# A change to a kernel

A Trainium2 kernel in Tile. Each change is traced through the code before it is run; then its result is given, and at the end why.

## The inputs

From the reference program:

~~~python
kernel_name = 'mk_seq_preln_d2_jaxref_r8_b5bab5'
~~~

The reference program's inputs, by name, type and shape:

~~~text
L0_attn_seq: float32 [2, 1024, 128]
L0_attn_ln_g: float32 [128]
L0_attn_ln_b: float32 [128]
L0_attn_in_proj_w: float32 [512, 128]
L0_attn_conv_w: float32 [256, 4]
L0_attn_conv_b: float32 [256]
L0_attn_x_proj_w: float32 [40, 256]
L0_attn_dt_proj_w: float32 [256, 8]
L0_attn_dt_proj_b: float32 [256]
L0_attn_A_log: float32 [256, 16]
L0_attn_D: float32 [256]
L0_attn_out_proj_w: float32 [128, 256]
L0_attn_res_scale: float32 []
L0_ffn_gate_W: float32 [128, 8]
L0_ffn_gate_b: float32 [8]
L0_ffn_W1: float32 [8, 128, 256]
L0_ffn_b1: float32 [8, 256]
L0_ffn_W2: float32 [8, 256, 128]
L0_ffn_b2: float32 [8, 128]
L0_ffn_ln_gamma: float32 [128]
L0_ffn_ln_beta: float32 [128]
L1_attn_Wq: float32 [6, 128, 128]
L1_attn_Wk: float32 [6, 128, 128]
L1_attn_bq: float32 [6, 128]
L1_attn_bk: float32 [6, 128]
L1_attn_ln1_w: float32 [6, 128]
L1_attn_ln1_b: float32 [6, 128]
L1_attn_ln2_w: float32 [6, 128]
L1_attn_ln2_b: float32 [6, 128]
L1_attn_ln3_w: float32 [6, 128]
L1_attn_ln3_b: float32 [6, 128]
L1_attn_W1: float32 [6, 512, 128]
L1_attn_b1: float32 [6, 512]
L1_attn_W2: float32 [6, 128, 512]
L1_attn_b2: float32 [6, 128]
L1_ffn_w_gate: float32 [352, 128]
L1_ffn_w_up: float32 [352, 128]
L1_ffn_w_down: float32 [128, 352]
~~~

## The kernel

This version passes the check below. Parts that the changes do not touch are left out, as marked.

~~~python
from contextlib import ExitStack
import concourse.bass as bass
import concourse.tile as tile
from concourse import mybir
from concourse.masks import make_identity
F32 = mybir.dt.float32
BF16 = mybir.dt.bfloat16
AF = mybir.ActivationFunctionType
ALU = mybir.AluOpType
AX = mybir.AxisListType
PSUM = bass.MemoryType.PSUM
P = 128
EPS = 1e-5
B, L, D = 2, 1024, 128
NT = B * L // P
TB = L // P
NS = 16
DI = 256
DTR = 8
KC = 4
NE, HE = 8, 256
NL, NH, DH, FF = 6, 16, 8, 512
DECAY = 16.0
FI = 352
BLK = 16
class Ctx:
    def __init__(self, tc, const):
        self.tc, self.nc = tc, tc.nc
        nc = self.nc
        self.ident = const.tile([P, P], F32, name="ident")
        make_identity(nc, self.ident)
        self.zero = const.tile([P, 1], F32, name="zero")
        nc.gpsimd.memset(self.zero, 0.0)
    def exp_ln_tables(self):
        self.tc.keep_in_program_order(
            self.nc.scalar.preload_act_table_set("natural_log_exp_and_others")
        )
def norm_stats(c, pool, src, n, who):
    nc = c.nc
    st = pool.tile([P, n, 6], F32, tag="ln_st", name=f"st_{who}")
    mv = pool.tile([P, n, 2], F32, tag="ln_mv", name=f"mv_{who}")
# ... lines 42 to 45 left out
    v = pool.tile([P, n], F32, tag="ln_v", name=f"v_{who}")
    nc.vector.tensor_scalar(v, mv[:, :, 1], EPS, None, ALU.add)
    y = pool.tile([P, n], F32, tag="ln_y", name=f"y_{who}")
    nc.scalar.activation(y, v, AF.Ln, bias=c.zero)
    nc.scalar.activation(y, y, AF.Exp, bias=c.zero, scale=-0.5)
    w = pool.tile([P, n], F32, tag="ln_w", name=f"w_{who}")
# ... lines 52 to 54 left out
    r = pool.tile([P, n], F32, tag="ln_r", name=f"r_{who}")
    nc.vector.tensor_mul(r, y, w)
    return mv, r
def norm(c, pool, dst, src, n, who):
    mv, r = norm_stats(c, pool, src, n, who)
    for t in range(n):
        c.nc.vector.tensor_scalar(
            dst[:, t, :], src[:, t, :], mv[:, t, 0:1], r[:, t : t + 1], ALU.subtract, ALU.mult
        )
def norm_affine(c, pool, dst, src, n, gain, shift, who):
    mv, r = norm_stats(c, pool, src, n, who)
    nc = c.nc
    for t in range(n):
        h = pool.tile([P, D], F32, tag="ln_h", name=f"h_{who}_{t}")
        nc.vector.scalar_tensor_tensor(
            h, src[:, t, :], mv[:, t, 0:1], gain, ALU.subtract, ALU.mult
        )
        nc.vector.scalar_tensor_tensor(
            dst[:, t, :], h, r[:, t : t + 1], shift, ALU.mult, ALU.add
        )
def transposed(c, psum, dst, src, n, who):
    nc = c.nc
    for q in range(0, n, 4):
        m = min(4, n - q)
        ps = psum.tile([P, 512], F32, tag="ps", name=f"tp_{who}_{q}")
        for t in range(m):
            nc.tensor.transpose(ps[:, t * P : (t + 1) * P], src[:, q + t, :], c.ident)
        nc.scalar.copy(dst[:, q * P : (q + m) * P], ps[:, : m * P])
def mamba(c, x, w):
    nc, tc = c.nc, c.tc
    NCT = DI // P
    with ExitStack() as ctx:
        wp = ctx.enter_context(tc.tile_pool(name="a_w", bufs=1))
        small = ctx.enter_context(tc.tile_pool(name="a_small", bufs=2))
        big = ctx.enter_context(tc.tile_pool(name="a_big", bufs=1))
        loop = ctx.enter_context(tc.tile_pool(name="a_loop", bufs=2))
        psum = ctx.enter_context(tc.tile_pool(name="a_ps", bufs=2, space=PSUM))
        psbc = ctx.enter_context(tc.tile_pool(name="a_psbc", bufs=3, space=PSUM))
        lng = wp.tile([P, 1], F32, name="lng")
        nc.sync.dma_start(lng, w["ln_g"].unsqueeze(1))
        lnb = wp.tile([P, 1], F32, name="lnb")
        nc.sync.dma_start(lnb, w["ln_b"].unsqueeze(1))
        win = wp.tile([P, 4, D], F32, name="win")
        nc.sync.dma_start(win, w["in_proj_w"].rearrange("(c p) d -> p c d", p=P))
        cw = wp.tile([P, NCT, KC], F32, name="cw")
        nc.sync.dma_start(cw, w["conv_w"].rearrange("(c p) k -> p c k", p=P))
        cb = wp.tile([P, NCT, 1], F32, name="cb")
        nc.sync.dma_start(cb, w["conv_b"].rearrange("(c p o) -> p c o", p=P, o=1))
        xpw = wp.tile([DTR + 2 * NS, DI], F32, name="xpw")
        nc.sync.dma_start(xpw, w["x_proj_w"])
        dtw = wp.tile([P, NCT, DTR], F32, name="dtw")
        nc.sync.dma_start(dtw, w["dt_proj_w"].rearrange("(c p) r -> p c r", p=P))
        dtb = wp.tile([P, NCT, 1], F32, name="dtb")
        nc.sync.dma_start(dtb, w["dt_proj_b"].rearrange("(c p o) -> p c o", p=P, o=1))
        alog = wp.tile([P, NCT, NS], F32, name="alog")
        nc.sync.dma_start(alog, w["A_log"].rearrange("(c p) s -> p c s", p=P))
        dskip = wp.tile([P, NCT, 1], F32, name="dskip")
        nc.sync.dma_start(dskip, w["D"].rearrange("(c p o) -> p c o", p=P, o=1))
        wout = wp.tile([P, NCT, P], F32, name="wout")
        nc.sync.dma_start(wout, w["out_proj_w"].rearrange("d (c e) -> d c e", e=P))
        rs = wp.tile([P, 1], F32, name="rs")
        nc.sync.dma_start(rs, w["res_scale"].partition_broadcast(P))
        winT = wp.tile([P, 4 * P], F32, name="winT")
        transposed(c, psum, winT, win, 4, "win")
        xpT = wp.tile([P, NCT, DTR + 2 * NS], F32, name="xpT")
        ps = psum.tile([P, 512], F32, tag="ps", name="ps_xpw")
# ... lines 121 to 126 left out
        dtwT = wp.tile([DTR, DI], F32, name="dtwT")
        ps = psum.tile([P, 512], F32, tag="ps", name="ps_dtw")
# ... lines 129 to 133 left out
        woutT = wp.tile([P, NCT * P], F32, name="woutT")
        transposed(c, psum, woutT, wout, NCT, "wout")
        na = wp.tile([P, NCT, NS], F32, name="na")
        nc.scalar.activation(na, alog, AF.Exp, bias=c.zero)
        nc.vector.tensor_scalar(na, na, -1.0, None, ALU.mult)
        sel = wp.tile([2 * NS, 2 * NS, P], F32, name="sel")
# ... lines 140 to 142 left out
        s = big.tile([P, NT, D], F32, name="s")
        xnT = [None] * B
        for b in range(B):
            tb = slice(b * TB, (b + 1) * TB)
            norm(c, small, s[:, tb, :], x[:, tb, :], TB, f"a0_{b}")
            xn = big.tile([P, TB, D], F32, tag="xn", name=f"xn_{b}")
            norm(c, small, xn, s[:, tb, :], TB, f"a1_{b}")
            nc.gpsimd.tensor_add(s[:, tb, :], s[:, tb, :], x[:, tb, :])
            xnT[b] = big.tile([P, L], F32, tag="xnT", bufs=2, name=f"xnT_{b}")
            for q in range(0, TB, 4):
                ps = psum.tile([P, 512], F32, tag="ps", name=f"ps_xn_{b}_{q}")
# ... lines 154 to 159 left out
        for b in range(B):
            xp = big.tile([P, NCT, L + KC - 1], F32, tag="xp", name=f"xp_{b}")
            nc.gpsimd.memset(xp[:, :, : KC - 1], 0.0)
            z = big.tile([P, NCT, L], F32, tag="zs", bufs=2, name=f"zs_{b}")
            for k in range(2 * NCT):
                for h in range(L // 512):
                    ps = psum.tile([P, 512], F32, tag="ps", name=f"ps_in_{b}_{k}_{h}")
# ... lines 167 to 182 left out
            xs = big.tile([P, NCT, L], F32, tag="xc", bufs=2, name=f"xc_{b}")
            for k in range(NCT):
                a = loop.tile([P, L], F32, tag="yc", name=f"cv_{b}_{k}")
# ... lines 186 to 196 left out
        for b in range(B):
            dtr = big.tile([DTR, L], F32, tag="dtr", name=f"dtr_{b}")
            bcs = big.tile([2 * NS, L], F32, tag="bc", bufs=2, name=f"bc_{b}")
            for h in range(L // 512):
                hs = slice(h * 512, (h + 1) * 512)
                for dst, lo, hi in ((dtr, 0, DTR), (bcs, DTR, nx)):
                    ps = psum.tile([P, 512], F32, tag="ps", name=f"ps_x_{b}_{h}_{lo}")
# ... lines 204 to 213 left out
            d = big.tile([P, NCT, L], F32, tag="dt", bufs=2, name=f"dt_{b}")
            for k in range(NCT):
                for h in range(L // 512):
                    hs = slice(h * 512, (h + 1) * 512)
                    ps = psum.tile([P, 512], F32, tag="ps", name=f"ps_dt_{b}_{k}_{h}")
# ... lines 219 to 221 left out
                    u = loop.tile([P, 512], F32, tag="sp_u", name=f"u_{b}_{k}_{h}")
                    nc.scalar.activation(u, ps, AF.Abs, bias=dtb[:, k, :])
                    nc.scalar.activation(u, u, AF.Exp, bias=c.zero, scale=-1.0)
                    ww = loop.tile([P, 512], F32, tag="sp_w", name=f"w_{b}_{k}_{h}")
                    nc.vector.tensor_scalar(ww, u, 1.0, None, ALU.add)
                    lg = loop.tile([P, 512], F32, tag="sp_l", name=f"l_{b}_{k}_{h}")
# ... lines 228 to 235 left out
            dx = big.tile([P, NCT, L], F32, tag="dtx", bufs=2, name=f"dtx_{b}")
# ... lines 237 to 243 left out
        for b in range(B):
            for j in range(NS):
                both = []
                for o in (j, NS + j):
                    ps = psbc.tile([P, L], F32, tag="bc", name=f"ps_bc_{b}_{o}")
# ... lines 249 to 254 left out
                for k in range(NCT):
                    da = loop.tile([P, L], F32, tag="da", name=f"da_{b}_{j}_{k}")
# ... lines 257 to 259 left out
                    db = loop.tile([P, L], F32, tag="db", name=f"db_{b}_{j}_{k}")
                    nc.vector.tensor_mul(db, dtx[b][:, k, :], both[0])
                    hh = loop.tile([P, L], F32, tag="hh", name=f"hh_{b}_{j}_{k}")
                    nc.vector.tensor_tensor_scan(hh, da, db, 0.0, ALU.mult, ALU.add)
                    yc = loop.tile([P, L], F32, tag="yc", name=f"yc_{b}_{j}_{k}")
# ... lines 265 to 268 left out
            for q in range(0, TB, 4):
                ps = psum.tile([P, 512], F32, tag="ps", name=f"ps_o_{b}_{q}")
# ... lines 271 to 288 left out
def load_moe(c, wp, w):
    nc = c.nc
    t = {}
    t["w1"] = wp.tile([P, NE, HE], F32, name="m_w1")
    nc.gpsimd.dma_start(t["w1"], w["W1"].rearrange("e d h -> d e h"))
    t["w2"] = wp.tile([P, NE, HE // P, D], F32, name="m_w2")
    nc.gpsimd.dma_start(t["w2"], w["W2"].rearrange("e (c p) d -> p e c d", p=P))
    return t
def moe(c, x, w, t):
    nc, tc = c.nc, c.tc
    NHC = HE // P
    with ExitStack() as ctx:
        wp = ctx.enter_context(tc.tile_pool(name="b_w", bufs=1))
        small = ctx.enter_context(tc.tile_pool(name="b_small", bufs=2))
        big = ctx.enter_context(tc.tile_pool(name="b_big", bufs=1))
        loop = ctx.enter_context(tc.tile_pool(name="b_loop", bufs=3))
        psum = ctx.enter_context(tc.tile_pool(name="b_ps", bufs=2, space=PSUM))
        psh = ctx.enter_context(tc.tile_pool(name="b_psh", bufs=2, space=PSUM))
        pso = ctx.enter_context(tc.tile_pool(name="b_pso", bufs=2, space=PSUM))
        gw = wp.tile([P, NE], F32, name="gw")
        nc.sync.dma_start(gw, w["gate_W"])
        gb = wp.tile([P, NE], F32, name="gb")
        nc.sync.dma_start(gb, w["gate_b"].partition_broadcast(P))
        b1n = wp.tile([NE * NHC, P], F32, name="b1n")
        nc.sync.dma_start(b1n, w["b1"].rearrange("e (c p) -> (e c) p", p=P))
        gam = wp.tile([P, D], F32, name="gam")
        nc.sync.dma_start(gam, w["ln_gamma"].partition_broadcast(P))
        bet = wp.tile([P, D], F32, name="bet")
        nc.sync.dma_start(bet, w["ln_beta"].partition_broadcast(P))
        b2d = wp.tile([P, NT, D], F32, name="b2d")
# ... lines 319 to 321 left out
        b1 = wp.tile([P, NE * NHC], F32, name="b1")
        ps = psum.tile([P, 512], F32, tag="ps", name="ps_b1")
        nc.tensor.transpose(ps[:, : NE * NHC], b1n, c.ident[: NE * NHC, : NE * NHC])
        nc.scalar.copy(b1, ps[:, : NE * NHC])
        first = wp.tile([P, NE, NE], F32, name="first")
# ... lines 327 to 336 left out
        u = big.tile([P, NT, D], F32, name="u")
        for q in range(0, NT, 4):
            norm(c, small, u[:, q : q + 4, :], x[:, q : q + 4, :], 4, f"b0_{q}")
        uT = big.tile([P, NT * P], F32, name="uT")
        transposed(c, psum, uT, u, NT, "u")
        ps = psum.tile([P, 512], F32, tag="ps", name="ps_gate")
# ... lines 343 to 346 left out
        g = big.tile([P, NT, NE], F32, name="g")
# ... lines 348 to 352 left out
        gm = big.tile([P, NT], F32, name="gm")
        nc.vector.tensor_reduce(gm, g, AX.X, ALU.max)
        nc.vector.tensor_sub(g, g, gm.unsqueeze(2).to_broadcast([P, NT, NE]))
        nc.scalar.activation(g, g, AF.Exp, bias=c.zero)
# ... lines 357 to 362 left out
        before = big.tile(shape, F32, name="before")
# ... lines 364 to 369 left out
        more = big.tile(shape, F32, name="more")
        nc.vector.tensor_tensor(more, of_f, of_e, ALU.is_gt)
        nc.vector.tensor_add(before, before, more)
        rank = big.tile([P, NT, NE], F32, name="rank")
        nc.vector.tensor_reduce(rank, before, AX.X, ALU.add)
        hot, val = [], []
        for i in range(2):
            o = big.tile([P, NT, NE], F32, name=f"hot_{i}")
            nc.vector.tensor_scalar(o, rank, float(i), None, ALU.is_equal)
            hv = big.tile([P, NT, NE], F32, name=f"hv_{i}")
            nc.vector.tensor_mul(hv, o, g)
            v = big.tile([P, NT], F32, name=f"val_{i}")
# ... lines 382 to 384 left out
        eo = [big.tile([P, NT, D], F32, name=f"eo_{i}") for i in range(2)]
        inT = [uT, big.tile([P, NT * P], F32, name="boostT")]
        for i in range(2):
            ps = psum.tile([P, 512], F32, tag="ps", name=f"ps_hot_{i}")
            nc.tensor.transpose(ps[:, :P], hot[i].rearrange("p t e -> p (t e)"), c.ident)
            hotT = loop.tile([P, P], F32, tag="hotT", name=f"hotT_{i}")
            nc.scalar.copy(hotT, ps[:, :P])
            for q in range(0, NT, 4):
                ps = psum.tile([P, 512], F32, tag="ps", name=f"ps_b2_{i}_{q}")
                nc.tensor.matmul(
# ... lines 395 to 397 left out
                    start=True,
                    stop=True,
                )
                nc.scalar.copy(eo[i][:, q : q + 4, :].rearrange("p t d -> p (t d)"), ps)
            for q in range(0, NT, 4):
                if i == 1:
                    bo = loop.tile([P, 4, D], F32, tag="bo", name=f"bo_{q}")
                    nc.vector.scalar_tensor_tensor(
                        bo, eo[0][:, q : q + 4, :], 0.5, u[:, q : q + 4, :], ALU.mult, ALU.add
                    )
                    transposed(c, psum, inT[1][:, q * P : (q + 4) * P], bo, 4, f"bo_{q}")
                for e in range(NE):
                    hT = loop.tile([P, NHC, 512], F32, tag="hT", name=f"hT_{i}_{q}_{e}")
                    ph = psh.tile([P, NHC, 512], F32, tag="ph", name=f"ph_{i}_{q}_{e}")
                    for k in range(NHC):
                        nc.tensor.matmul(
                            ph[:, k, :],
                            t["w1"][:, e, k * P : (k + 1) * P],
                            inT[i][:, q * P : (q + 4) * P],
                            start=True,
                            stop=True,
                        )
                        nc.scalar.activation(
                            hT[:, k, :],
                            ph[:, k, :],
                            AF.Relu,
                            bias=b1[:, e * NHC + k : e * NHC + k + 1],
                        )
                    po = pso.tile([P, 4, D], F32, tag="po", name=f"po_{i}_{q}_{e}")
                    for m in range(4):
                        for k in range(NHC):
                            nc.tensor.matmul(
                                po[:, m, :],
                                hT[:, k, m * P : (m + 1) * P],
# ... lines 432 to 435 left out
                    for m in range(4):
                        nc.vector.scalar_tensor_tensor(
# ... lines 438 to 440 left out
                            eo[i][:, q + m, :],
                            ALU.mult,
                            ALU.add,
                        )
        for q in range(0, NT, 4):
            for m in range(q, q + 4):
                for i in range(2):
                    nc.vector.scalar_tensor_tensor(
                        u[:, m, :], eo[i][:, m, :], val[i][:, m : m + 1], u[:, m, :],
                        ALU.mult, ALU.add,
                    )
            o = loop.tile([P, 4, D], F32, tag="bo", name=f"fo_{q}")
            norm_affine(c, small, o, u[:, q : q + 4, :], 4, gam, bet, f"b1_{q}")
            nc.gpsimd.tensor_add(x[:, q : q + 4, :], o, x[:, q : q + 4, :])
def load_encoder(c, wp, w):
    nc = c.nc
    t = {}
    for k, n in (("b1", NL * FF // P), ("bq", NL), ("bk", NL)):
        t[k] = wp.tile([n, P], F32, name=f"e_{k}n")
        nc.gpsimd.dma_start(t[k], w[k].rearrange("l (c p) -> (l c) p", p=P))
    return t
LNS = ("ln1_w", "ln1_b", "ln2_w", "ln2_b", "ln3_w", "ln3_b", "b2")
class Encoder:
    NPART, LAG = 3, 6
    ROWS = 9 * DH
    GH = 4
    def __init__(self, c, ctx, x, w, t):
# ... lines 468 to 470 left out
        pool = lambda name, bufs, **kw: ctx.enter_context(tc.tile_pool(name=name, bufs=bufs, **kw))
        self.wp = pool("c_w", 1)
        self.wl = pool("c_wl", 2)
        self.small = pool("c_small", 3)
        self.act = pool("c_act", 2)
        self.parts = pool("c_parts", 1)
        self.ep = pool("c_e", 8)
        self.kp = pool("c_k", 5)
        self.qp = pool("c_q", 2)
        self.loop = pool("c_loop", 2)
        self.dram = pool("c_dram", 2, space=bass.MemoryType.DRAM)
        self.pss = pool("c_pss", 3, space=PSUM)
        self.psa = pool("c_psa", 1, space=PSUM)
        self.scale = float(DH) ** -0.5
        wp = self.wp
        nrel = 2 * L - P
        self.rel = wp.tile([P, nrel], F32, name="rel")
        nc.gpsimd.iota(
            self.rel,
            pattern=[[-1, nrel]],
            base=L - P,
            channel_multiplier=1,
            allow_small_or_imprecise_dtypes=True,
        )
        nc.scalar.activation(self.rel, self.rel, AF.Abs, bias=c.zero)
        nc.scalar.activation(self.rel, self.rel, AF.Exp, bias=c.zero, scale=-1.0 / DECAY)
        nc.vector.tensor_scalar(self.rel, self.rel, float(NH), None, ALU.mult)
        self.cols = {}
        for k in ("b1", "bq", "bk"):
            n = t[k].shape[0]
            ps = self.psum(f"ps_e_{k}")
            nc.tensor.transpose(ps[:, :n], t[k], c.ident[:n, :n])
            self.cols[k] = wp.tile([P, n], F32, name=f"e_{k}")
            nc.scalar.mul(self.cols[k], ps[:, :n], self.scale if k == "bq" else 1.0)
        self.weights = {}
        self.h = [None] * B
        self.r = [None] * B
        self.qk = [None] * B
    def psum(self, name):
        return self.pss.tile([P, L], F32, tag="sc", name=name)
    def layer(self, l):
        if l in self.weights:
            return self.weights[l]
        nc, w, wl = self.nc, self.w, self.wl
        raw = {}
        raw["wqk"] = wl.tile([P, 2, D], F32, tag="e_Wqk", bufs=1, name=f"e_Wqk_{l}")
        for i, k in enumerate(("Wq", "Wk")):
            nc.sync.dma_start(raw["wqk"][:, i, :], w[k][l])
        raw["w1"] = wl.tile([P, FF // P, D], F32, tag="e_W1", bufs=1, name=f"e_W1_{l}")
        nc.sync.dma_start(raw["w1"], w["W1"][l].rearrange("(c p) i -> p c i", p=P))
        raw["w2"] = wl.tile([P, FF // P, P], F32, tag="e_W2", bufs=1, name=f"e_W2_{l}")
        nc.sync.dma_start(raw["w2"], w["W2"][l].rearrange("o (c p) -> o c p", p=P))
        t = {}
        for k in LNS:
            t[k] = wl.tile([P, D], F32, tag=f"e_{k}", name=f"e_{k}_{l}")
            nc.sync.dma_start(t[k], w[k][l].partition_broadcast(P))
        for k, r in raw.items():
            n = r.shape[1]
            t[k] = wl.tile([P, n * P], F32, tag=f"{k}T", name=f"{k}T_{l}")
            ps = self.psum(f"ps_{k}_{l}")
            for i in range(n):
                nc.tensor.transpose(ps[:, i * P : (i + 1) * P], r[:, i, :], self.c.ident)
            nc.scalar.copy(t[k], ps[:, : n * P])
        self.weights[l] = t
        return t
    def hidden(self, b, who):
        h = self.act.tile([P, TB, D + 1], F32, tag=f"x{b}", name=f"h_{who}")
        self.nc.gpsimd.memset(h[:, :, D : D + 1], 1.0)
        return h
    def transposed(self, src, who):
        ps = self.psum(f"tp_{who}")
        for t in range(TB):
            self.nc.tensor.transpose(ps[:, t * P : (t + 1) * P], src[:, t, :D], self.c.ident)
        dst = self.act.tile([P, L], F32, tag="hT", name=f"hT_{who}")
        self.nc.scalar.copy(dst, ps)
        return dst
    def norm(self, dst, src, who, gain=None, shift=None):
        nc, small, c = self.nc, self.small, self.c
        n = TB
        st = small.tile([P, n, 6], F32, tag="ln_st", name=f"st_{who}")
        mv = small.tile([P, n, 2], F32, tag="ln_mv", name=f"mv_{who}")
        for q in range(0, n, 4):
            for t in range(q, q + 4):
                nc.vector.bn_stats(st[:, t, :], src[:, t, :D])
            yield
        for t in range(n):
            nc.vector.bn_aggr(mv[:, t, :], st[:, t, :])
        v = small.tile([P, n], F32, tag="ln_v", name=f"v_{who}")
        nc.vector.tensor_scalar(v, mv[:, :, 1], EPS, None, ALU.add)
        yield
        y = small.tile([P, n], F32, tag="ln_y", name=f"y_{who}")
        nc.scalar.activation(y, v, AF.Ln, bias=c.zero)
        nc.scalar.activation(y, y, AF.Exp, bias=c.zero, scale=-0.5)
        yield
        yield
        r = small.tile([P, n], F32, tag="ln_r", name=f"r_{who}")
        nc.vector.tensor_mul(r, v, y)
        nc.vector.tensor_mul(r, r, y)
        nc.vector.tensor_scalar(r, r, -0.5, 1.5, ALU.mult, ALU.add)
        nc.vector.tensor_mul(r, y, r)
        yield
        shape = [P, n, D]
        nc.vector.tensor_sub(
            dst[:, :, :D], src[:, :, :D], mv[:, :, 0:1].to_broadcast(shape)
        )
        yield
        nc.vector.tensor_mul(dst[:, :, :D], dst[:, :, :D], r.unsqueeze(2).to_broadcast(shape))
        yield
        if gain is not None:
            nc.gpsimd.tensor_mul(
                dst[:, :, :D], dst[:, :, :D], gain.unsqueeze(1).to_broadcast(shape)
            )
            yield
            nc.gpsimd.tensor_add(
                dst[:, :, :D], dst[:, :, :D], shift.unsqueeze(1).to_broadcast(shape)
            )
            yield
            yield
    def project(self, l, b):
        nc = self.nc
        who = f"{l}_{b}"
        tl = self.layer(l)
        yield
        hT = self.transposed(self.h[b], f"h_{who}")
        yield
        yield
        dr = []
        for i, k in enumerate(("bq", "bk")):
            ps = self.psum(f"ps_{k}_{who}")
            for s in range(L // 512):
                ss = slice(s * 512, (s + 1) * 512)
                nc.tensor.matmul(
                    ps[:, ss], tl["wqk"][:, i * P : (i + 1) * P], hT[:, ss], start=True, stop=True
                )
            yield
            o = self.parts.tile([P, L], F32, tag="qk", name=f"{k}_{who}")
            nc.scalar.activation(
                o,
                ps,
                AF.Identity,
                bias=self.cols[k][:, l : l + 1],
                scale=self.scale if i == 0 else 1.0,
            )
            yield
            d = self.dram.tile([self.NPART, P, L], BF16, tag=f"d_{k}", name=f"d_{k}_{who}")
            for j in range(self.NPART):
                part = self.parts.tile([P, L], BF16, tag=f"part{j}", name=f"part_{k}_{who}_{j}")
                nc.gpsimd.tensor_copy(part, o)
                if j < self.NPART - 1:
                    nc.gpsimd.tensor_sub(o, o, part)
                nc.sync.dma_start(d[j], part)
                yield
                yield
            dr.append(d)
        self.qk[b] = {"who": who, "q": dr[0], "k": dr[1], "kt": [], "qt": []}
        self.load_queries(b)
        for g in range(2):
            self.load_keys(b)
        yield
    def load_queries(self, b):
        qk = self.qk[b]
        n = len(qk["qt"])
        q = self.qp.tile([self.ROWS, NH, 2 * P], BF16, tag="q", name=f"q_{qk['who']}_{n}")
        for r in range(9):
            self.nc.sync.dma_start(
                q[r * DH : (r + 1) * DH],
                qk["q"][r // 3, :, n * 2 * P : (n + 1) * 2 * P].rearrange(
                    "(h d) t -> d h t", d=DH
                ),
            )
        qk["qt"].append(q)
    def load_keys(self, b):
        qk = self.qk[b]
        g = len(qk["kt"])
        k = self.kp.tile([self.ROWS, self.GH, L], BF16, tag="k", name=f"k_{qk['who']}_{g}")
        n = self.GH * DH
        for r in range(9):
            self.nc.sync.dma_start(
                k[r * DH : (r + 1) * DH],
                qk["k"][r % 3, g * n : (g + 1) * n, :].rearrange("(h d) t -> d h t", d=DH),
            )
        qk["kt"].append(k)
    def between(self, l, b):
        nc, act = self.nc, self.act
        NF = FF // P
        who = f"{l}_{b}"
        tl = self.layer(l)
        r = self.r[b]
        h1 = act.tile([P, TB, D], F32, tag="h1", bufs=1, name=f"h1_{who}")
        yield from self.norm(h1, r, f"c1_{who}", tl["ln1_w"], tl["ln1_b"])
        h2 = act.tile([P, TB, D], F32, tag="h2", bufs=1, name=f"h2_{who}")
        yield from self.norm(h2, h1, f"c2_{who}", tl["ln2_w"], tl["ln2_b"])
        h2T = self.transposed(h2, f"h2_{who}")
        yield
        h2b = act.tile([P, TB, D], F32, tag="h1", bufs=1, name=f"h2b_{who}")
        nc.gpsimd.tensor_add(h2b, h2, tl["b2"].unsqueeze(1).to_broadcast([P, TB, D]))
        yield
        ff = act.tile([P, NF, L], F32, tag="ff", bufs=1, name=f"ff_{who}")
        for k in range(NF):
            ps = self.psum(f"ps_f1_{who}_{k}")
            for s in range(L // 512):
                ss = slice(s * 512, (s + 1) * 512)
                nc.tensor.matmul(
                    ps[:, ss], tl["w1"][:, k * P : (k + 1) * P], h2T[:, ss], start=True, stop=True
                )
            yield
            nc.scalar.activation(
                ff[:, k, :],
                ps,
                AF.Relu,
                bias=self.cols["b1"][:, l * NF + k : l * NF + k + 1],
            )
            yield
        r3 = act.tile([P, TB, D], F32, tag="h2", bufs=1, name=f"r3_{who}")
        for q in range(0, TB, 4):
            ps = self.psum(f"ps_f2_{who}_{q}")
            for m in range(4):
                for k in range(NF):
                    nc.tensor.matmul(
                        ps[:, m * P : (m + 1) * P],
                        ff[:, k, (q + m) * P : (q + m + 1) * P],
                        tl["w2"][:, k * P : (k + 1) * P],
                        start=k == 0,
                        stop=k == NF - 1,
                    )
                if m == 1:
                    yield
            yield
            nc.vector.tensor_add(
                r3[:, q : q + 4, :].rearrange("p t d -> p (t d)"),
                ps[:, : 4 * P],
                h2b[:, q : q + 4, :].rearrange("p t d -> p (t d)"),
            )
            yield
        hn = self.hidden(b, who)
        yield from self.norm(hn, r3, f"c3_{who}", tl["ln3_w"], tl["ln3_b"])
        self.h[b] = hn
        if l + 1 < NL:
            yield from self.project(l + 1, b)
        else:
            bs = slice(b * TB, (b + 1) * TB)
            nc.gpsimd.tensor_add(self.x[:, bs, :], hn[:, :, :D], self.x[:, bs, :])
    def attention(self, l, b, other):
        nc, act = self.nc, self.act
        who = f"{l}_{b}"
        hb, qk = self.h[b], self.qk[b]
        r = act.tile([P, TB, D], F32, tag="r", name=f"r_{who}")
        self.r[b] = r
        steps = TB * NH
        es, todo = {}, []
        stats = {}
        done = 0
        acc = {}
        sa_of = {}
        def add_up(s):
            m, hh = divmod(s, NH)
            if hh == 0:
                acc[m] = self.psa.tile([P, TB, P], F32, tag="acc", name=f"acc_{who}_{m}")
            e = es.pop(s)
            for n in range(TB):
                nc.tensor.matmul(
                    acc[m][:, n, :],
                    e[:, n * P : (n + 1) * P],
                    self.c.ident,
                    is_transpose=True,
                    start=hh == 0 and n % 4 == 0,
                    stop=hh == NH - 1,
                    skip_group_check=True,
                )
        for s in range(steps + self.LAG + 6):
            m, hh = divmod(s, NH)
            if s < steps:
                if hh == 0:
                    nm = self.small.tile([P, NH], F32, tag="nm", name=f"nm_{who}_{m}")
                    z = self.small.tile([P, NH], F32, tag="z", name=f"z_{who}_{m}")
                    stats[m] = nm, z
                    if m % 2 == 0 and m + 2 < TB:
                        self.load_queries(b)
                if m == 0 and hh % self.GH == 0 and hh // self.GH + 2 < NH // self.GH:
                    self.load_keys(b)
                nm, z = stats[m]
                sc = self.psum(f"sc_{who}_{s}")
                q = qk["qt"][m // 2][:, hh, (m % 2) * P : (m % 2 + 1) * P]
                for i in range(L // 512):
                    ss = slice(i * 512, (i + 1) * 512)
                    nc.tensor.matmul(
                        sc[:, ss],
                        q,
                        qk["kt"][hh // self.GH][:, hh % self.GH, ss],
                        start=True,
                        stop=True,
                    )
                nc.vector.tensor_reduce(nm[:, hh : hh + 1], sc, AX.X, ALU.max, negate=True)
            t = s - self.LAG
            if t >= 0:
                at, ah = divmod(t, NH)
                if t < steps and not (ah == 0 and at > 0):
                    if ah == 1 and at > 0:
                        add_up(t - 1)
                    add_up(t)
                if ah == NH - 1 and t < steps:
                    todo.append(at)
            if s < steps:
                e = self.ep.tile([P, L], F32, tag="e", name=f"e_{who}_{s}")
                nc.scalar.activation(
                    e, sc, AF.Exp, bias=nm[:, hh : hh + 1], accum_out=z[:, hh : hh + 1]
                )
                es[s] = e
            u = s - 1
            if 0 <= u < steps and u % 2 == 1:
                um, uh = divmod(u, NH)
                z = stats[um][1]
                rz = self.small.tile([P, 2], F32, tag="rz", bufs=4, name=f"rz_{who}_{u}")
                nc.vector.reciprocal(rz, z[:, uh - 1 : uh + 1])
                for i in range(2):
                    e = es[u - 1 + i]
                    if uh - 1 + i == NH - 1:
                        rel = L - P - um * P
                        nc.vector.scalar_tensor_tensor(
                            e, e, rz[:, i : i + 1], self.rel[:, rel : rel + L], ALU.mult, ALU.add
                        )
                    else:
                        nc.gpsimd.tensor_scalar(e, e, rz[:, i : i + 1], 1.0, ALU.mult, ALU.mult)
            if t >= 0 and t % NH == NH - 1 and t < steps:
                at = t // NH
                prT = self.loop.tile([P, TB, P], F32, tag="prT", name=f"prT_{who}_{at}")
                nc.scalar.activation(prT, acc.pop(at), AF.Exp, bias=self.c.zero, scale=1.0 / NH)
                sa_of[at] = prT
            if t >= 0 and t % NH == 3 and t // NH - 1 in sa_of:
                at = t // NH - 1
                prT = sa_of.pop(at)
                sa = self.psum(f"sa_{who}_{at}")
                for n in range(TB):
                    nc.tensor.matmul(
                        sa[:, : D + 1], prT[:, n, :], hb[:, n, :], start=n == 0, stop=n == TB - 1
                    )
                rz2 = self.small.tile([P, 1], F32, tag="rz2", name=f"rz2_{who}_{at}")
                nc.vector.reciprocal(rz2, sa[:, D : D + 1])
                nc.vector.scalar_tensor_tensor(
                    r[:, at, :], sa[:, :D], rz2, hb[:, at, :D], ALU.mult, ALU.add
                )
            done = step_other(other, s, done)
        return
    def run(self):
        nc = self.nc
        for b in range(B):
            hb = self.hidden(b, f"in_{b}")
            for _ in self.norm(hb, self.x[:, b * TB : (b + 1) * TB, :], f"c0_{b}"):
                pass
            self.h[b] = hb
        drain(self.project(0, 0))
        other = self.project(0, 1)
        for l in range(NL):
            for b in range(B):
                self.attention(l, b, other)
                drain(other)
                other = self.between(l, b)
        drain(other)
def drain(pieces):
    for _ in pieces:
        pass
def step_other(pieces, s, done):
    while done < (s - 2) * 2 // 3:
        next(pieces, None)
        done += 1
    return done
def encoder(c, x, w, t):
    with ExitStack() as ctx:
        e = Encoder(c, ctx, x, w, t)
        with c.tc.manual_schedule(
            engines={
                mybir.EngineType.PE,
                mybir.EngineType.DVE,
                mybir.EngineType.Activation,
                mybir.EngineType.Pool,
            }
        ):
            e.run()
def fp4(c, pool, dst, src, n, who):
# ... lines 850 to 853 left out
    am = pool.tile([P, n], F32, tag=f"q_am{n}", name=f"am_{who}")[:rows]
    nc.vector.tensor_reduce(
        am, src.rearrange(blocks, k=BLK), AX.X, ALU.max, apply_absolute_value=True
    )
    sc = pool.tile([P, n], F32, tag=f"q_sc{n}", name=f"sc_{who}")[:rows]
    nc.vector.tensor_scalar(sc, am, 1.0 / 6.0, 1e-12, ALU.mult, ALU.max)
    nc.vector.reciprocal(am, sc)
    sg = pool.tile([P, cols], F32, tag=f"q_sg{n}", name=f"sg_{who}")[:rows]
    nc.scalar.activation(sg, src, AF.Sign, bias=c.zero[:rows])
    a = pool.tile([P, cols], F32, tag=f"q_a{n}", name=f"a_{who}")[:rows]
    nc.scalar.activation(a, src, AF.Abs, bias=c.zero[:rows])
    nc.gpsimd.tensor_mul(
        a.rearrange(blocks, k=BLK),
        a.rearrange(blocks, k=BLK),
        am.unsqueeze(2).to_broadcast([rows, n, BLK]),
    )
    q = pool.tile([P, cols], F32, tag=f"q_q{n}", name=f"q_{who}")[:rows]
    nc.vector.tensor_scalar(q, a, 5.0, 2.0, ALU.is_gt, ALU.mult)
    for mid in (3.5, 2.5):
        nc.vector.scalar_tensor_tensor(q, a, mid, q, ALU.is_gt, ALU.add)
    nc.vector.tensor_scalar(q, q, 2.0, None, ALU.mult)
    for mid in (1.75, 1.25, 0.75, 0.25):
        nc.vector.scalar_tensor_tensor(q, a, mid, q, ALU.is_gt, ALU.add)
    nc.vector.scalar_tensor_tensor(q, q, 0.5, sg, ALU.mult, ALU.mult)
    nc.gpsimd.tensor_mul(
        dst.rearrange(blocks, k=BLK),
        q.rearrange(blocks, k=BLK),
        sc.unsqueeze(2).to_broadcast([rows, n, BLK]),
    )
def load_fp4(c, wp, w):
    nc = c.nc
    t = {}
    for k in ("w_gate", "w_up"):
        t[k] = wp.tile([P, 3, D], F32, name=f"f_{k}")
        nc.gpsimd.dma_start(t[k][:, 0:2, :], w[k][0 : 2 * P, :].rearrange("(c p) d -> p c d", p=P))
        nc.gpsimd.dma_start(t[k][: FI - 2 * P, 2, :], w[k][2 * P : FI, :])
    t["w_down"] = wp.tile([P, FI], F32, name="f_w_down")
    nc.gpsimd.dma_start(t["w_down"], w["w_down"])
    return t
def fp4_ffn(c, x, out, t):
    nc, tc = c.nc, c.tc
    chunks = [(0, P), (P, P), (2 * P, FI - 2 * P)]
    with ExitStack() as ctx:
        wp = ctx.enter_context(tc.tile_pool(name="d_w", bufs=1))
        small = ctx.enter_context(tc.tile_pool(name="d_small", bufs=3))
        loop = ctx.enter_context(tc.tile_pool(name="d_loop", bufs=3))
        psum = ctx.enter_context(tc.tile_pool(name="d_ps", bufs=3, space=PSUM))
        psg = ctx.enter_context(tc.tile_pool(name="d_psg", bufs=2, space=PSUM))
        wT = {}
        for k in ("w_gate", "w_up"):
            wT[k] = wp.tile([P, FI], F32, name=f"f_{k}T")
            ps = psum.tile([P, 512], F32, tag="ps", name=f"ps_{k}")
            for i, (at, m) in enumerate(chunks):
                wq = loop.tile([P, D], F32, tag="wq", name=f"wq_{k}_{i}")
                fp4(c, small, wq[:m], t[k][:m, i, :], D // BLK, f"{k}_{i}")
                nc.tensor.transpose(ps[:, at : at + m], wq[:m], c.ident[:m, :m])
            nc.scalar.copy(wT[k], ps[:, :FI])
        wd = wp.tile([P, FI], F32, name="f_wd")
        fp4(c, small, wd, t["w_down"], FI // BLK, "w_down")
        wdT = wp.tile([P, 3, D], F32, name="f_wdT")
        ps = psum.tile([P, 512], F32, tag="ps", name="ps_wd")
        for i, (at, m) in enumerate(chunks):
            nc.tensor.transpose(ps[:m, i * D : (i + 1) * D], wd[:, at : at + m], c.ident)
            nc.scalar.copy(wdT[:m, i, :], ps[:m, i * D : (i + 1) * D])
        uqT = wp.tile([P, NT * P], F32, name="f_uqT")
        for q in range(0, NT, 4):
            u = loop.tile([P, 4, D], F32, tag="u", name=f"u_{q}")
            norm(c, small, u, x[:, q : q + 4, :], 4, f"d0_{q}")
            uq = loop.tile([P, 4, D], F32, tag="uq", name=f"uq_{q}")
            fp4(
                c,
                small,
                uq.rearrange("p t d -> p (t d)"),
                u.rearrange("p t d -> p (t d)"),
# ... lines 928 to 931 left out
        for m in range(NT):
            ut = uqT[:, m * P : (m + 1) * P]
            pg = psg.tile([P, 512], F32, tag="pg", name=f"pg_{m}")
            nc.tensor.matmul(pg[:, :FI], ut, wT["w_gate"], start=True, stop=True)
            pu = psg.tile([P, 512], F32, tag="pu", name=f"pu_{m}")
            nc.tensor.matmul(pu[:, :FI], ut, wT["w_up"], start=True, stop=True)
            hg = loop.tile([P, FI], F32, tag="hg", name=f"hg_{m}")
            nc.scalar.activation(hg, pg[:, :FI], AF.Silu, bias=c.zero)
            nc.vector.tensor_mul(hg, hg, pu[:, :FI])
            hq = loop.tile([P, FI], F32, tag="hq", name=f"hq_{m}")
            fp4(c, small, hq, hg, FI // BLK, f"h_{m}")
            ps = psum.tile([P, 512], F32, tag="ps", name=f"ps_hq_{m}")
            for i, (at, k) in enumerate(chunks):
                nc.tensor.transpose(ps[:k, i * P : (i + 1) * P], hq[:, at : at + k], c.ident)
            hqT = loop.tile([P, 3, P], F32, tag="hqT", name=f"hqT_{m}")
            nc.scalar.copy(hqT[:, 0:2, :].rearrange("p c t -> p (c t)"), ps[:, : 2 * P])
            k = chunks[2][1]
            nc.scalar.copy(hqT[:k, 2, :], ps[:k, 2 * P : 3 * P])
            po = psum.tile([P, 512], F32, tag="ps", name=f"po_{m}")
            for i, (at, k) in enumerate(chunks):
                nc.tensor.matmul(po[:, :D], hqT[:k, i, :], wdT[:k, i, :], start=i == 0, stop=i == 2)
            o = loop.tile([P, D], F32, tag="o", name=f"o_{m}")
            nc.vector.tensor_add(o, po[:, :D], x[:, m, :])
            nc.sync.dma_start(out[m * P : (m + 1) * P, :], o)
def part(w, prefix):
    return {k[len(prefix) :]: v for k, v in w.items() if k.startswith(prefix)}
def program(tc, w, out):
    with ExitStack() as ctx:
        const = ctx.enter_context(tc.tile_pool(name="const", bufs=1))
        xs = ctx.enter_context(tc.tile_pool(name="x", bufs=1))
# ... lines 962 to 964 left out
        x = xs.tile([P, NT, D], F32, name="x")
        for q in range(0, NT, 4):
            tc.nc.sync.dma_start(x[:, q : q + 4, :], seq[:, q : q + 4, :])
        with tc.tile_pool(name="w_moe", bufs=1) as wp:
# ... lines 969 to 971 left out
        with tc.tile_pool(name="w_enc", bufs=1) as wp:
# ... lines 973 to 976 left out
_INS = [
# ... lines 978 to 986 left out
def kernel(**inputs):
# ... lines 988 to 992 left out
    for name in _INS:
        a = np.ascontiguousarray(inputs[name])
        arrays[f"in_{name}"] = a
        w[name] = nc.dram_tensor(
            f"in_{name}", a.shape, mybir.dt.from_np(a.dtype), kind="ExternalInput"
        ).ap()
    out = nc.dram_tensor("out", (B, L, D), F32, kind="ExternalOutput").ap()
    with tile.TileContext(nc) as tc:
        program(tc, w, out)
    r = run_bass_kernel_spmd(nc, [arrays], core_ids=[0])
    return r.results[0]["out"]
~~~

## The check

Each version is built for the chip and then run in the instruction-level simulator with its race detector on. The run must end, and the outputs must be finite and agree with the reference within bounds. A version can fail by a data race, a semaphore race, a deadlock, NaN or inf, wrong values, a read of memory that it has not written, or a refusal by the build. The simulator fills memory that was never written with NaN and refuses most reads of bytes that still belong to an earlier tile. Tile gives a tile its slot at its first write; tiles of one tag take their slots in the order in which the code first writes them, while other ready work may be reordered; a deadlock over slots is found when the kernel is built.

## Change 1, to the kernel above

~~~diff
--- before.py
+++ after.py
@@ -710,130 +710,135 @@
         else:
             bs = slice(b * TB, (b + 1) * TB)
             nc.gpsimd.tensor_add(self.x[:, bs, :], hn[:, :, :D], self.x[:, bs, :])
-    def attention(self, l, b, other):
-        nc, act = self.nc, self.act
+    def begin(self, i):
+        l, b = divmod(i, B)
         who = f"{l}_{b}"
-        hb, qk = self.h[b], self.qk[b]
-        r = act.tile([P, TB, D], F32, tag="r", name=f"r_{who}")
+        r = self.act.tile([P, TB, D], F32, tag="r", name=f"r_{who}")
         self.r[b] = r
-        steps = TB * NH
-        es, todo = {}, []
-        stats = {}
-        done = 0
-        acc = {}
-        sa_of = {}
-        def add_up(s):
-            m, hh = divmod(s, NH)
-            if hh == 0:
-                acc[m] = self.psa.tile([P, TB, P], F32, tag="acc", name=f"acc_{who}_{m}")
-            e = es.pop(s)
-            for n in range(TB):
-                nc.tensor.matmul(
-                    acc[m][:, n, :],
-                    e[:, n * P : (n + 1) * P],
-                    self.c.ident,
-                    is_transpose=True,
-                    start=hh == 0 and n % 4 == 0,
-                    stop=hh == NH - 1,
-                    skip_group_check=True,
+        return {"l": l, "b": b, "who": who, "h": self.h[b], "r": r, "qk": self.qk[b]}
+    def scores(self, a, s):
+        nc = self.nc
+        m, hh = divmod(s, NH)
+        qk = a["qk"]
+        if hh == 0:
+            for k in ("nm", "z"):
+                a[k, m] = self.small.tile([P, NH], F32, tag=k, name=f"{k}_{a['who']}_{m}")
+            if m % 2 == 0 and m + 2 < TB:
+                self.load_queries(a["b"])
+        if m == 0 and hh % self.GH == 0 and hh // self.GH + 2 < NH // self.GH:
+            self.load_keys(a["b"])
+        sc = self.psum(f"sc_{a['who']}_{s}")
+        q = qk["qt"][m // 2][:, hh, (m % 2) * P : (m % 2 + 1) * P]
+        for i in range(L // 512):
+            ss = slice(i * 512, (i + 1) * 512)
+            nc.tensor.matmul(
+                sc[:, ss], q, qk["kt"][hh // self.GH][:, hh % self.GH, ss], start=True, stop=True
+            )
+        nc.vector.tensor_reduce(a["nm", m][:, hh : hh + 1], sc, AX.X, ALU.max, negate=True)
+        a["sc", s] = sc
+    def exponentials(self, a, s):
+        m, hh = divmod(s, NH)
+        e = self.ep.tile([P, L], F32, tag="e", name=f"e_{a['who']}_{s}")
+        self.nc.scalar.activation(
+            e,
+            a.pop(("sc", s)),
+            AF.Exp,
+            bias=a["nm", m][:, hh : hh + 1],
+            accum_out=a["z", m][:, hh : hh + 1],
+        )
+        a["e", s] = e
+    def scaled(self, a, s):
+        nc = self.nc
+        m, hh = divmod(s, NH)
+        rz = self.small.tile([P, 2], F32, tag="rz", bufs=4, name=f"rz_{a['who']}_{s}")
+        nc.vector.reciprocal(rz, a["z", m][:, hh : hh + 2])
+        for i in range(2):
+            e = a["e", s + i]
+            if hh + i == NH - 1:
+                at = L - P - m * P
+                nc.vector.scalar_tensor_tensor(
+                    e, e, rz[:, i : i + 1], self.rel[:, at : at + L], ALU.mult, ALU.add
                 )
-        for s in range(steps + self.LAG + 6):
-            m, hh = divmod(s, NH)
-            if s < steps:
-                if hh == 0:
-                    nm = self.small.tile([P, NH], F32, tag="nm", name=f"nm_{who}_{m}")
-                    z = self.small.tile([P, NH], F32, tag="z", name=f"z_{who}_{m}")
-                    stats[m] = nm, z
-                    if m % 2 == 0 and m + 2 < TB:
-                        self.load_queries(b)
-                if m == 0 and hh % self.GH == 0 and hh // self.GH + 2 < NH // self.GH:
-                    self.load_keys(b)
-                nm, z = stats[m]
-                sc = self.psum(f"sc_{who}_{s}")
-                q = qk["qt"][m // 2][:, hh, (m % 2) * P : (m % 2 + 1) * P]
-                for i in range(L // 512):
-                    ss = slice(i * 512, (i + 1) * 512)
-                    nc.tensor.matmul(
-                        sc[:, ss],
-                        q,
-                        qk["kt"][hh // self.GH][:, hh % self.GH, ss],
-                        start=True,
-                        stop=True,
-                    )
-                nc.vector.tensor_reduce(nm[:, hh : hh + 1], sc, AX.X, ALU.max, negate=True)
-            t = s - self.LAG
-            if t >= 0:
-                at, ah = divmod(t, NH)
-                if t < steps and not (ah == 0 and at > 0):
-                    if ah == 1 and at > 0:
-                        add_up(t - 1)
-                    add_up(t)
-                if ah == NH - 1 and t < steps:
-                    todo.append(at)
-            if s < steps:
-                e = self.ep.tile([P, L], F32, tag="e", name=f"e_{who}_{s}")
-                nc.scalar.activation(
-                    e, sc, AF.Exp, bias=nm[:, hh : hh + 1], accum_out=z[:, hh : hh + 1]
-                )
-                es[s] = e
-            u = s - 1
-            if 0 <= u < steps and u % 2 == 1:
-                um, uh = divmod(u, NH)
-                z = stats[um][1]
-                rz = self.small.tile([P, 2], F32, tag="rz", bufs=4, name=f"rz_{who}_{u}")
-                nc.vector.reciprocal(rz, z[:, uh - 1 : uh + 1])
-                for i in range(2):
-                    e = es[u - 1 + i]
-                    if uh - 1 + i == NH - 1:
-                        rel = L - P - um * P
-                        nc.vector.scalar_tensor_tensor(
-                            e, e, rz[:, i : i + 1], self.rel[:, rel : rel + L], ALU.mult, ALU.add
-                        )
-                    else:
-                        nc.gpsimd.tensor_scalar(e, e, rz[:, i : i + 1], 1.0, ALU.mult, ALU.mult)
-            if t >= 0 and t % NH == NH - 1 and t < steps:
-                at = t // NH
-                prT = self.loop.tile([P, TB, P], F32, tag="prT", name=f"prT_{who}_{at}")
-                nc.scalar.activation(prT, acc.pop(at), AF.Exp, bias=self.c.zero, scale=1.0 / NH)
-                sa_of[at] = prT
-            if t >= 0 and t % NH == 3 and t // NH - 1 in sa_of:
-                at = t // NH - 1
-                prT = sa_of.pop(at)
-                sa = self.psum(f"sa_{who}_{at}")
-                for n in range(TB):
-                    nc.tensor.matmul(
-                        sa[:, : D + 1], prT[:, n, :], hb[:, n, :], start=n == 0, stop=n == TB - 1
-                    )
-                rz2 = self.small.tile([P, 1], F32, tag="rz2", name=f"rz2_{who}_{at}")
-                nc.vector.reciprocal(rz2, sa[:, D : D + 1])
-                nc.vector.scalar_tensor_tensor(
-                    r[:, at, :], sa[:, :D], rz2, hb[:, at, :D], ALU.mult, ALU.add
-                )
-            done = step_other(other, s, done)
-        return
+            else:
+                nc.gpsimd.tensor_scalar(e, e, rz[:, i : i + 1], 1.0, ALU.mult, ALU.mult)
+    def added(self, a, s):
+        m, hh = divmod(s, NH)
+        if hh == 0:
+            a["acc", m] = self.psa.tile([P, TB, P], F32, tag="acc", name=f"acc_{a['who']}_{m}")
+        e = a.pop(("e", s))
+        for n in range(TB):
+            self.nc.tensor.matmul(
+                a["acc", m][:, n, :],
+                e[:, n * P : (n + 1) * P],
+                self.c.ident,
+                is_transpose=True,
+                start=hh == 0 and n % 4 == 0,
+                stop=hh == NH - 1,
+                skip_group_check=True,
+            )
+    def second(self, a, m):
+        prT = self.loop.tile([P, TB, P], F32, tag="prT", name=f"prT_{a['who']}_{m}")
+        self.nc.scalar.activation(
+            prT, a.pop(("acc", m)), AF.Exp, bias=self.c.zero, scale=1.0 / NH
+        )
+        a["prT", m] = prT
+    def mixed(self, a, m):
+        nc = self.nc
+        prT = a.pop(("prT", m))
+        sa = self.psum(f"sa_{a['who']}_{m}")
+        for n in range(TB):
+            nc.tensor.matmul(
+                sa[:, : D + 1], prT[:, n, :], a["h"][:, n, :], start=n == 0, stop=n == TB - 1
+            )
+        rz2 = self.small.tile([P, 1], F32, tag="rz2", name=f"rz2_{a['who']}_{m}")
+        nc.vector.reciprocal(rz2, sa[:, D : D + 1])
+        nc.vector.scalar_tensor_tensor(
+            a["r"][:, m, :], sa[:, :D], rz2, a["h"][:, m, :D], ALU.mult, ALU.add
+        )
     def run(self):
-        nc = self.nc
         for b in range(B):
             hb = self.hidden(b, f"in_{b}")
-            for _ in self.norm(hb, self.x[:, b * TB : (b + 1) * TB, :], f"c0_{b}"):
-                pass
+            drain(self.norm(hb, self.x[:, b * TB : (b + 1) * TB, :], f"c0_{b}"))
             self.h[b] = hb
         drain(self.project(0, 0))
-        other = self.project(0, 1)
-        for l in range(NL):
-            for b in range(B):
-                self.attention(l, b, other)
-                drain(other)
-                other = self.between(l, b)
-        drain(other)
+        between = self.project(0, 1)
+        steps = TB * NH
+        n = NL * B * steps
+        lag = self.LAG
+        atts = {}
+        def of(s):
+            return atts[s // steps], s % steps
+        for s in range(n + lag + NH):
+            if s < n:
+                if s % steps == 0:
+                    if s:
+                        drain(between)
+                    atts[s // steps] = self.begin(s // steps)
+                self.scores(*of(s))
+            t = s - lag
+            if 0 <= t < n and (t % NH or t == 0):
+                if t % NH == 1 and t > 1:
+                    self.added(*of(t - 1))
+                self.added(*of(t))
+            if s < n:
+                self.exponentials(*of(s))
+            if s % 2 == 0 and 2 <= s <= n:
+                self.scaled(*of(s - 2))
+            if 0 <= t < n and t % NH == NH - 1:
+                a, ts = of(t)
+                self.second(a, ts // NH)
+            if t >= NH and t % NH == 3 and t - NH < n:
+                a, ts = of(t - NH)
+                self.mixed(a, ts // NH)
+                if ts // NH == TB - 1:
+                    drain(between)
+                    between = self.between(a["l"], a["b"])
+            elif s % 3 and s % steps > lag + 3:
+                next(between, None)
+        drain(between)
 def drain(pieces):
     for _ in pieces:
         pass
-def step_other(pieces, s, done):
-    while done < (s - 2) * 2 // 3:
-        next(pieces, None)
-        done += 1
-    return done
 def encoder(c, x, w, t):
     with ExitStack() as ctx:
         e = Encoder(c, ctx, x, w, t)
~~~

### Trace

1. Hunks in order.
 - `attention` is removed. `begin(i)` maps i to (l, b), creates `r` (tag "r", 2 buffers) and captures `self.h[b]` and `self.qk[b]`.
 - `scores`: tags "nm" and "z" (3), `psum` "sc" (3), query and key loads.
 - `exponentials`: tag "e" (8). `scaled`: "rz" (4).
 - `added`: PSUM "acc" (1). `second`: "prT" (2). `mixed`: a "sc" tile and "rz2".
 - `run`: one loop over n = 6*2*128 = 1536 steps plus 22, with `between` advanced inside it. `step_other` is removed.

2. Names and keys. Tiles sit under tuple keys such as `a["z", m]`. `("sc", s)` is written in `scores` and popped in `exponentials` in the same trip. `("e", s)` is written in `exponentials` and popped in `added`; `("acc", m)` is popped in `second`, `("prT", m)` in `mixed`. Only the removed `attention` called `step_other`, in the printed lines. `__init__` is partly left out, but `self.nc`, `self.x` and `self.c` are used by unchanged methods. No name is left undefined.

3. Do all 128 steps of each attention reach `added` exactly once, in order? The guard is `0 <= t < n and (t % NH or t == 0)`, with t = s-6.
 - t=0 adds 0. At t=1, `t > 1` is false, so only 1 is added. t=2..15 add singly.
 - t=16 is skipped; t=17 adds 16, then 17.
 - t=128 is skipped; t=129 adds `of(128)`, which is (attention 1, step 0), then step 1.
 - The last, t=1535, has remainder 15 and is added.
 Each group therefore gets its `start` at hh=0 for n=0 and n=4, one per 2 KiB bank, and its 16 heads' transposes with the same flags as the removed code. Count and order agree.

4. Is the single "acc" buffer free when it is asked for? `second` runs at t%16==15, for instance s=21, and reads acc 0. Acc 1 is first written at t=17, s=23. At the seam, acc 7 of attention 0 is read at s=133 (t=127), and attention 1's first write is at s=135. The only reader always precedes the next writer in code, so no cycle forms.

5. `scaled` runs at even s with `2 <= s <= n`, on steps s-2 and s-1. At s=2, hh=0 reads z[:, 0:2], both written at s=0 and s=1. At s=16 it handles 14 and 15, the latter through `self.rel`. At s=128, `of(126)` still gives attention 0 with m=7. At s=1536 it gives 1534. The e tiles are popped only at s=t+6 or t+7, later than s=t+2. Columns of z are written before they are read.

6. Slots of "e": after `exponentials(s)` the live ones are s-5..s, six, or seven in the trip where t is skipped. At s=22: 16..22, seven of 8 slots. At the seam, s=134 holds 128..134, also seven. The pipeline running across attentions adds none, since `added` precedes `exponentials` in each trip.

7. "sc" PSUM: three tiles of 4 KiB, six banks, beside acc's two. In one trip `scores` opens a tile and `exponentials` closes it. A generator may hold one tile over a yield, for example `ps_f1`. `mixed` opens `sa` after `exponentials` and consumes it within the call. The most open at once is two. A drain at s=128 finds no score tile open. Three slots suffice with the four manual engines in program order.

8. `mixed`: condition `t >= NH and t % NH == 3 and t - NH < n`. First t=19, `of(3)`, m=0; `prT` 0 was made at t=15. A middle trip is t=131: `of(115)`, m=7 of attention 0. The last is t=1539, s=1545, inside the range limit 1558. prT of the next group appears at t=31, so one or two are live at most.

9. Could `between` start before all of r is written? For attention i it is created after `mixed` of m=7, at s=128(i+1)+9, and is lazy. It reads `self.r[b]`, which `begin(i)` set and `begin(i+2)` replaces only after `drain(between)` at s=128(i+2). The slot of r_i is next written by attention i+2 at offset 25, after that drain. The r reads are closed by the drain before `begin`.

10. Does each attention see the right h and qk? Attention i+2 has the same b as i. `between(i)` sets `self.h[b]` and then `self.qk[b]` through `project`; the drain at 128(i+2) completes it, then `begin` captures. Attention 0 uses the drained `project(0, 0)`; attention 1 uses `project(0, 1)`, drained at s=128. Meanwhile `mixed(i, 7)` at offset 9 still uses the captured h, while the replacement `hidden` is written later, by `between(i)`, into the other of two slots. No stale h.

11. Queries and keys. Query tiles have two slots. In attention 0, `project(0, 1)` takes its 20 `next` calls at s=10,11,13,...,23,26,...,40 (25 goes to `mixed`), so q0' is requested at s=40, after q2 at s=32. It can take q1's slot, free after s=63; q3, requested at s=64, takes q2's after s=95 and is needed at s=96. Keys: four live plus k0' fill five slots; k1' needs group 0's, last read at s=115. Could k1' block q3? Both DMAs are on sync, which is not in `manual_schedule`'s engines, so the not yet ready k1' need not be placed before the ready q3. Nothing more in that project depends on k1' before s=128. No cycle of slots follows.

12. Later seams: `between` has 33 yields in norms, 16 for transpose, h2b and feed-forward, and 20 in project, 69 in all. About 75 calls fit between offsets 10 and 127; the drain covers any rest. At s=128(i+1), `load_queries` and `load_keys` want slots last read at offset 127 or earlier of the finished attention, all before in code. `load_queries(a["b"])` uses `self.qk[b]`, the same dict as `a["qk"]`, as that b's project runs only in the next attention.

13. DRAM tiles "d_bq" and "d_bk" are declared in a pool with `bufs=2`. `between(i)` writes a third during attention i+1, when attention i has issued all its loads (queries by offset 64, keys by 4). The layer tiles likewise: layer l+1 is loaded in `between(l, 0)`, after `between(l-1, 1)`, the last user of layer l-1, was drained. `layer` is printed enough to show the caching by l.

14. The end: at s=1536 there is no drain since `s < n` is false. At s=1545 `mixed` of attention 11 drains `between` of attention 10 and creates the last, which the final `drain(between)` finishes. Both `x` halves are added.

15. Operands: the instructions keep engine, shapes and flags. GpSimd still touches only SBUF (`e`, `rz`), and PSUM is read by VectorE and ScalarE; the Trainium skill's PSUM page bars GpSimd from PSUM, and nothing new breaks that. Each VectorE instruction here has at most one PSUM tensor input, the limit on the same page.

16. Weighing: no fault was found. The riskiest new access is attention i+1's scores and key loads while attention i's tail is still being summed; it is closed by `drain(between)` before `self.begin(s // steps)` and by the captured `a["h"]` and `a["r"]`. The forecast is that the version passes, with slot scheduling on the sync queue as the remaining doubt.

Verdict before the run: it passes the check (chance of passing: 88 in 100).

### Result

The version passed the check. It also gave the right result on a Trainium2 chip.

## Why change 1 passed

A near version deadlocked:

~~~text
DeadlockException: Deadlock detected!
Tile e_Wqk_2_12291 (needed by I-12292, InstDMACopy from kernel.py::518) is waiting for a slot of tag 'e_Wqk' of pool 'c_wl' (bufs=1); all of that tag's slots are held by e_Wqk_1_7279.
Tile e_W1_2_12294 (needed by I-12295, InstDMACopy from kernel.py::520) is waiting for a slot of tag 'e_W1' of pool 'c_wl' (bufs=1); all of that tag's slots are held by e_W1_1_7282.
Tile e_W2_2_12296 (needed by I-12297, InstDMACopy from kernel.py::522) is waiting for a slot of tag 'e_W2' of pool 'c_wl' (bufs=1); all of that tag's slots are held by e_W2_1_7284.
[cut]
~~~

From that version to this one:

~~~diff
--- before.py
+++ after.py
@@ -812,5 +812,6 @@
             if s < n:
                 if s % steps == 0:
-                    drain(between)
+                    if s:
+                        drain(between)
                     atts[s // steps] = self.begin(s // steps)
                 self.scores(*of(s))
~~~

The place most easily broken is key storage: `self.kp = pool("c_k", 5)`. Attention 0 reads its four key groups in every m, so none is free before group 0's last read at s=115. `project(0, 0)` loads groups 0 and 1; `scores` requests group 2 at s=0 and group 3 at s=4.

`if s:` skips the drain at s=0. `project(0, 1)` then advances only from s=10 by `elif s % 3 and s % steps > lag + 3:`, and its 20th `next`, at s=40, makes its key requests. Four groups are held by then; its first takes the fifth slot and its second waits for s=115.

In the near version `drain(between)` at s=0 issues both of those requests first. Four slots are taken, group 2 takes the fifth, and group 3 has none. The scores of s=12 read group 3, while attention 1's keys are freed only after attention 0. The deciding rule, from the code and Tile's slot order: slots of one tag go in code order of first write.

The printed part of the message names only `e_Wqk`, `e_W1` and `e_W2`. These are likely downstream: layer 1's raw tiles wait for transposes behind the stuck scores. The key tile is likely in the part marked `[cut]`.

The trace in hindsight. Step 11 decided it: four live groups plus k0' fill the five slots, k1' waits for s=115, and the 20 calls end at s=40; all of this recounts. It did not name `if s:` as the line that puts attention 0's last key request first, and step 16 picked the seam between attentions as the riskiest place instead. 

Step 11's ordering of k1' and q3 on the sync queue rested on Tile being free to place ready work; the pass settles that doubt for this build. Step 13 rested on `layer`, which is printed in full, and its caching by l bears the step out.

To carry over. When a prefetching generator is drained or advanced at a new place, count the slots of each tag in the new code order, and check that the consumer's own remaining loads are requested before the prefetch takes slots that are freed only after that consumer ends, or can still take a slot that the consumer itself frees before they are needed.
